# A change to a kernel

A Trainium2 kernel in raw Bass. Each change is traced through the code before it is run; then its result is given, and at the end why.

## The inputs

From the reference program:

~~~python
kernel_name = 'mk_prb_d2_jaxref_r8_9ec310'
~~~

The reference program's inputs, by name, type and shape:

~~~text
L0_attn_x: float32 [2, 1024, 128]
L0_attn_wq: float32 [128, 128]
L0_attn_wk: float32 [128, 128]
L0_attn_wv: float32 [128, 128]
L0_attn_wgq: float32 [128, 64]
L0_attn_wgk: float32 [128, 64]
L0_attn_wgv: float32 [128, 64]
L0_attn_r_out_w: float32 [64, 128]
L0_attn_gate_local_w: float32 [16, 8]
L0_attn_gate_remote_w: float32 [16, 8]
L0_attn_w_out: float32 [128, 128]
L0_ffn_wg: float32 [128, 8]
L0_ffn_w1: float32 [8, 128, 512]
L0_ffn_b1: float32 [8, 512]
L0_ffn_w2: float32 [8, 512, 128]
L0_ffn_b2: float32 [8, 128]
L1_attn_Wq: float32 [128, 128]
L1_attn_bq: float32 [128]
L1_attn_Wk: float32 [128, 128]
L1_attn_bk: float32 [128]
L1_attn_Wv: float32 [128, 128]
L1_attn_bv: float32 [128]
L1_attn_Wo: float32 [128, 128]
L1_attn_bo: float32 [128]
L1_ffn_Wgate: float32 [128, 8]
L1_ffn_bgate: float32 [8]
L1_ffn_W1: float32 [8, 128, 256]
L1_ffn_b1: float32 [8, 256]
L1_ffn_W2: float32 [8, 128, 256]
L1_ffn_b2: float32 [8, 256]
L1_ffn_Wg: float32 [8, 256, 256]
L1_ffn_bg: float32 [8, 256]
L1_ffn_Wl: float32 [8, 256, 256]
L1_ffn_bl: float32 [8, 256]
L1_ffn_W3: float32 [8, 256, 128]
L1_ffn_b3: float32 [8, 128]
~~~

## The kernel

This version passes the check below. Parts that the changes do not touch are left out, as marked.

~~~python
from contextlib import ExitStack
import numpy as np
import concourse.bass as bass
from concourse import mybir
F32 = mybir.dt.float32
BF16 = mybir.dt.bfloat16
I32 = mybir.dt.int32
U32 = mybir.dt.uint32
ALU = mybir.AluOpType
ACT = mybir.ActivationFunctionType
X = mybir.AxisListType.X
P = 128
B, S = 2, 1024
N = B * S
T = N // P
E = 8
WIN = 32
NLAT = 64
CH = 256
NCH = S // CH
NC = B * NCH
NB = CH // WIN
NP2 = NB // 2
UL, UG = NP2, CH // P
U = UL + UG
NU = NC * U
HD = 8
HG = 4
LH = 8
# ... lines 30 to 36 stand in the diff
NEG = -1e30
F0 = 512
CAP = N // E
J0 = E * CAP // P
F1 = 256
J1 = 2 * N // P + E - 1
W12, WGL, W3 = 2 * F1, 4 * F1, 2 * P
# ... lines 44 to 50 stand in the diff
at = 128 * len(WEIGHTS)
for name, width in (("wgq", 64), ("wgk", 64), ("wgv", 64), ("wg", 8), ("Wgate", 8), ("glw", 1), ("grw", 1), ("bq", 1)):
    COL[name] = at
    at += width
NW = at
CF = {}
at = 0
for name, width in (("ident", 128), ("heads", 128), ("heads_hgd", 128), ("mine", 4), ("mine_u", 4), ("gk_head", 8), ("rep8", 8), ("rep4", 4), ("rep2", 2), ("later", 64), ("head", P // 8), ("iota_e", 8), ("iota_j", J1),
                    ("trash0", J0), ("trash1", J1), ("reset", 128), ("thresholds", 16), ("thresholds_one", E), ("row_high", 1), ("row_low", T), ("part", 1)):
    CF[name] = at
    at += width
NCF = at
CB = {}
at = 0
for name, width in (("before", 128), ("not_after", 128), ("ones", 128), ("iota", 128), ("spread", 128), ("local", 512), ("first", 512)):
    CB[name] = at
    at += width
NCB = at
def constants():
    p = np.arange(P)
    f = {"ident": np.eye(P), "heads": p[:, None] // HD == p[None] // HD}
    c = np.arange(P)
    head_of = 4 * (c // 8 % 4) + c // 32
    f["heads_hgd"] = p[:, None] // HD == head_of[None]
    f["mine"] = (p[:, None] // HD % 4 == np.arange(4)[None]) / np.sqrt(np.float32(HD))
    f["mine_u"] = p[:, None] // 32 == np.arange(4)[None]
    f["gk_head"] = (p[:, None] // HD == np.arange(LH)[None]) * (NLAT / S / np.sqrt(np.float32(HD)))
    for r in (8, 4, 2):
        f[f"rep{r}"] = (p[:, None] // (P // r) == np.arange(r)[None]) * (NLAT / S)
    f["later"] = np.where(np.arange(64)[None] > p[:, None] - 64, NEG, 0)
    f["head"] = p[:, None] // HD == np.arange(P // HD)[None]
    f["iota_e"] = np.broadcast_to(np.arange(E), (P, E))
    f["iota_j"] = np.broadcast_to(np.arange(J1), (P, J1))
    f["trash0"] = N + P * np.arange(J0)[None] + p[:, None]
    f["trash1"] = 1 + 2 * N + P * np.arange(J1)[None] + p[:, None]
    f["reset"] = np.broadcast_to(np.arange(P) % T != 0, (P, P))
    f["thresholds"] = np.broadcast_to(P * np.arange(16), (P, 16))
    f["thresholds_one"] = np.ones((P, E))
    n = np.arange(2 * T)[None]
    f["row_high"] = 1 + p[:, None]
    f["row_low"] = np.broadcast_to(n[:, 0:T], (P, T))
    f["part"] = p[:, None]
    b = {"before": p[:, None] < p[None], "not_after": np.where(p[:, None] < p[None], 0, -1), "ones": np.ones((P, P)), "iota": np.broadcast_to(p, (P, P))}
    i = p[:, None] % WIN
    b["spread"] = p[:, None] == p[None] % WIN
    j = np.arange(64)[None]
    local = (j > i) & (j <= i + WIN)
    b["local"] = np.where(np.tile(local, (1, 8)), 0, NEG)
    b["first"] = np.where(np.tile(np.concatenate([local & (j >= WIN), local], 1), (1, 4)), 0, NEG)
    cf, cb = np.zeros((P, NCF), np.float32), np.zeros((P, NCB), mybir.dt.np(BF16))
    for src, dst, cols in ((f, cf, CF), (b, cb, CB)):
        for k, v in src.items():
            dst[:, cols[k]:cols[k] + v.shape[1]] = v
    return cf, cb
class Steps:
    def __init__(self, eng, sem):
        self.eng, self.sem, self.n, self.base = eng, sem, 0, 0
    def __call__(self, ins):
        self.mark(ins)
        self.wait()
    def mark(self, ins):
        ins.then_inc(self.sem, 1)
        self.n += 1
    def wait(self, back=0):
        self.eng.wait_ge(self.sem, self.base + (self.n - back))
def tile_turns(eng, step):
    for i in range(J1 + 4):
        step(0, i, True)
def expert_reader(eng, te):
    loaded = {}
    def expert_of(q, k):
        key = (id(q), k)
        if key not in loaded:
            loaded[key] = (q, eng.value_load(te[0:1, bass.ds(4 * q + k, 1)], min_val=0, max_val=E - 1))
        return loaded[key][1]
    return expert_of
def program(nc, ins, out):
    ctx = ExitStack()
    def sb(name, shape, dt=F32):
        return ctx.enter_context(nc.sbuf_tensor(name, shape, dt))
# ... lines 131 to 137 left out
    with ctx:
# ... lines 139 to 234 left out
        dve_own, pool_own = sem("dve_own"), sem("pool_own")
        s_to, s_kneg, s_qneg, s_ids, s_gated, s_added = (sem(n) for n in ("scatter_rows", "k_clipped", "q_clipped", "parts_in_slots", "y0_gated", "y0_added"))
# ... lines 237 to 249 left out
        s_att, s_attT, s_near, s_rrem, s_remt, s_remT, s_rem, s_mixr, s_mix, s_proj, s_x1 = (sem(n) for n in (
# ... lines 251 to 351 left out
        def _(pool):
# ... lines 353 to 420 left out
            def add_rows(n, i):
# ... lines 422 to 425 left out
                pool.wait_ge(s_x1, n - 1)
                pool.tensor_tensor(x[:, tiles_, :], x[:, tiles_, :], xn[:, tiles_, :], ALU.add).then_inc(s_added, 1)
            windows(0)
            split_heads(0)
            for n in range(NC):
# ... lines 431 to 436 left out
                if n in (BACK, BACK + 1):
                    for i in range(2 * (n - BACK), 2 * (n - BACK) + 2):
                        add_rows(n, i)
                if n == FFN0_AFTER - 1:
# ... lines 441 to 444 left out
                if n == FFN0_AFTER:
# ... lines 446 to 514 left out
        def _(act):
# ... lines 516 to 616 left out
            for n in range(NC):
# ... lines 618 to 652 left out
                if n == FFN0_AFTER:
# ... lines 654 to 725 left out
        def _(pe):
# ... lines 727 to 787 left out
            def queries(n):
                if n:
                    pe.wait_ge(s_vd, 2 * n)
                if n == FFN0_AFTER + 2:
# ... lines 792 to 887 left out
            def experts():
                g = U * (FFN0_AFTER + 1)
# ... lines 890 to 892 left out
                for e in range(E):
                    pe.wait_ge(s_we[e % NWE], 32 * (e // NWE + 1))
                    pe.wait_ge(s_xgT, e + 1)
                    for f in range(4):
                        if e == 0 and f < 2:
                            pe.wait_ge(s_exp, g - 1 + f)
                        if e == 0 and f >= 2:
                            pe.wait_ge(s_or, UG * FFN0_AFTER + f - 1)
# ... lines 901 to 908 left out
                    else:
                        pe.wait_ge(s_vd, 2 * FFN0_AFTER + 4)
                        pe.wait_ge(s_x1, FFN0_AFTER)
# ... lines 912 to 942 left out
            for n in range(NC):
                more = n + 1 < NC
                g = U * n
                if n != FFN0_AFTER + 1:
# ... lines 947 to 952 left out
                if n >= 2:
                    pe.wait_ge(s_x1, n - 1)
# ... lines 955 to 963 left out
                if n and n != FFN0_AFTER + 1:
# ... lines 965 to 1007 left out
                if n == 1:
                    pe.wait_ge(s_x1, 1)
                    inverse()
                if n == FFN0_AFTER:
# ... lines 1012 to 1020 left out
            pe.wait_ge(s_x1, NC - 1)
# ... lines 1022 to 1125 left out
        def _(dve):
# ... lines 1127 to 1268 left out
                dve.tensor_copy(lg[:].rearrange("p t e -> p (t e)"), bank[5][:, 0:T * E]).then_inc(s_lgread, 1)
                dve.wait_ge(s_lgread, 1)
                best(m1, id1, oh)
                tt(ta[:], lg[:], over_e(m1[:]), ALU.subtract)
                dve.sem_inc(s_gin, 1)
                count(oh)
            def place():
                dve.wait_ge(s_gexp, 1)
                reduce(esum[:], tb[:], ALU.add)
                own(dve.reciprocal(gate[:], esum[:]))
                own_position(oh, own_pos[:])
                ts(keep[:], own_pos[:], float(CAP), ALU.is_lt)
                tt(gate[:], gate[:], keep[:], ALU.mult)
                stt(slot[:, 0, :], id1[:], float(CAP), own_pos[:], ALU.mult, ALU.add)
                ts(keep[:], keep[:], float(-2 * N), ALU.mult, float(2 * N), ALU.add)
                tt(slot[:, 0, :], slot[:, 0, :], keep[:], ALU.add)
            dve.wait_ge(s_zero, 7)
            att = att_flat.rearrange("p (g d) -> p g d", d=HD)
            def sums(n):
                b, at = n // NCH, n % NCH
                src = xnT[:, b, WIN + CH * at:WIN + CH * at + CH].rearrange("p (n k) -> p n k", k=S // NLAT)
                own(dve.tensor_reduce(sumT[:, b, 16 * at:16 * at + 16], src, X, ALU.add))
                reps = REPS[at]
                if n:
                    dve.wait_ge(s_k, n + 1)
                dve.tensor_copy(sumR[:].rearrange("p (r n) -> p r n", r=reps),
                                sumT[:, b, 0:P // reps].unsqueeze(1).broadcast_to([P, reps, P // reps])).then_inc(s_sum, 1)
            def shift(g):
                n, u = divmod(g, U)
                parts, each = (8, 64) if u < UL else (LH, P // REPS[n % NCH])
                s3 = bank[g % 2][:, 0:parts * each].rearrange("p (b j) -> p b j", j=each)
                dve.wait_ge(s_S, g + 1)
                dve.tensor_reduce(rmax[:, g % 2, :], s3, X, ALU.max).then_inc(s_max, 1)
                dve.wait_ge(s_max, g + 1)
                if g >= 2:
                    dve.wait_ge(s_tr, g - 1)
                dve.tensor_tensor(shifted[:, g % 2, 0:parts * each].rearrange("p (b j) -> p b j", j=each), s3,
                                  rmax[:, g % 2, :].unsqueeze(2).broadcast_to([P, parts, each]), ALU.subtract).then_inc(s_sub, 1)
            def local_out(n):
                dve.wait_ge(s_ol, UL * n + UL)
                own(dve.reciprocal(rsum[:], oall[:, :, 32]))
                for hh in range(HG):
                    rows = slice(32 * hh, 32 * hh + 32)
                    last = dve.tensor_tensor(att[rows], oall[rows, :, HD * hh:HD * hh + HD], rsum[rows].unsqueeze(2).broadcast_to([32, NB * 4, HD]), ALU.mult)
                last.then_inc(s_att, 1)
                dve.wait_ge(s_att, n + 1)
                dve.transpose(attT_flat, att_flat).then_inc(s_attT, 1)
            def remote_out(n, t):
                g, reps = U * n + UL + t, REPS[n % NCH]
                dve.wait_ge(s_pv, g + 1)
                o = bank[4 + g % 2][:, 0:P * LH // reps].rearrange("p (g x) -> p g x", x=P)[:, :, 0:9 * reps].rearrange("p g (r o) -> p g r o", o=9)
                if n or t:
                    dve.wait_ge(s_or, UG * n + t)
                dve.reciprocal(rrem[:].rearrange("p (g r) -> p g r", r=reps), o[:, :, :, HD]).then_inc(s_rrem, 1)
                dve.wait_ge(s_rrem, UG * n + t + 1)
                if t == 0 and n:
                    dve.wait_ge(s_remt, n)
                to = remn[:].rearrange("p (h s d) -> p h s d", s=4, d=HD)[:, :, 2 * t:2 * t + 2, :].rearrange("p h g d -> p g h d")
                sums_ = rrem[:].rearrange("p (g h) -> p g h", g=2)
                for a in range(2):
                    if reps == 8:
                        v_ = o[:, 0, 4 * a:4 * a + 4, 0:HD]
                    elif reps == 4:
                        v_ = o[:, a, :, 0:HD]
                    else:
                        v_ = o[:, 2 * a:2 * a + 2, :, 0:HD]
                    to_, s_ = to[:, a], sums_[:, a]
                    if reps == 2:
                        to_, s_ = to_.rearrange("p (g r) d -> p g r d", r=2), s_.rearrange("p (g r) -> p g r", r=2)
                    last = dve.tensor_tensor(to_, v_, s_.unsqueeze(len(v_.shape) - 1).broadcast_to(list(v_.shape)), ALU.mult)
                last.then_inc(s_or, 1)
            def near_part(n):
                dve.wait_ge(s_attT, n + 1)
                dve.wait_ge(s_tg, n + 1)
                dve.scalar_tensor_tensor(near[:], tg[:, n % 2, 0, :], 1.0, attT_flat, ALU.add, ALU.mult).then_inc(s_near, 1)
            def mixed(n):
                dve.wait_ge(s_rem, n + 1)
                dve.scalar_tensor_tensor(mix[:], tg[:, n % 2, 1, :], 1.0, bank[7][:, 0:CH], ALU.add, ALU.mult).then_inc(s_mixr, 1)
                dve.wait_ge(s_mixr, n + 1)
                dve.wait_ge(s_near, n + 1)
# ... lines 1349 to 1356 stand in the diff
                for j in range(J0):
                    e, s = divmod(j, 2)
                    dve.wait_ge(s_y, j + 1)
                    dve.tensor_tensor(rows0[:, j, :], bank[6 + s][:, 0:P], b2e[:, e % NWE, :], ALU.add).then_inc(s_ysb, 1)
            dve.wait_ge(s_xTs, 4)
            sums(0)
            shift(0)
            shift(1)
            for n in range(NC):
                more = n + 1 < NC
                g = U * n
                if n == FFN0_AFTER + 1:
                    remote_out(n - 1, 0)
                    remote_out(n - 1, 1)
                    experts()
                shift(g + 2)
                if n == 0:
                    choose_expert()
                elif n != FFN0_AFTER + 1:
                    remote_out(n - 1, 0)
                shift(g + 3)
                if n and n != FFN0_AFTER + 1:
                    remote_out(n - 1, 1)
                if n == 1:
                    one_hot_slots(5)
                shift(g + 4)
                if n:
                    near_part(n - 1)
                else:
                    positions()
                if n == 1:
                    one_hot_slots(10, 5)
                shift(g + 5)
                if n:
                    mixed(n - 1)
                else:
                    place()
                if n == 1:
                    one_hot_slots(T, 10)
                if n == BACK + 1:
                    spread(slice(0, 8))
                if n == NC - 1:
                    dve.wait_ge(s_x1, NC - 2)
                    statistics(range(8, 12))
                    spread(slice(8, 12))
                if more:
                    shift(g + 6)
                    sums(n + 1)
                if n == 0:
                    slot_factors(0, T, J0)
                if more:
                    shift(g + 7)
                if n:
                    onto_stream(n - 1)
                if n == BACK:
                    dve.wait_ge(s_added, 2)
                    statistics(range(0, 8))
                if n == 1:
                    invert()
                local_out(n)
            dve.wait_ge(s_x1, NC - 1)
            statistics(range(12, 14))
            remote_out(NC - 1, 0)
            remote_out(NC - 1, 1)
            first, rest = slice(0, 8), slice(8, 16)
            dve.wait_ge(s_lg, 2)
            read_logits(first, bank[6])
            dve.wait_ge(s_lgread, 2)
            near_part(NC - 1)
            best(m1, id1, oh, first)
            mixed(NC - 1)
            onto_stream(NC - 1)
            dve.wait_ge(s_x1, NC)
            statistics(range(14, 16))
            spread(slice(12, 16))
            for t in (12, 14):
                last = dve.tensor_scalar(xn[:, t, :], x[:, t, :], mv[:, t, 0:1], rstd[:, t:t + 1], ALU.subtract, ALU.mult)
            last.then_inc(s_xn, 1)
            second_best(first)
            dve.wait_ge(s_lg, 3)
            read_logits(rest, bank[5])
            dve.wait_ge(s_lgread, 3)
            best(m1, id1, oh, rest)
            second_best(rest)
            own(dve.tensor_tensor(chosen_bf[:].rearrange("p e t -> p t e"), oh, oh2, ALU.add))
            own(dve.tensor_tensor_scan(upto_bf[:].rearrange("p e t -> p (e t)"), c("reset", P),
                                       chosen_bf[:].rearrange("p e t -> p (e t)"), 0.0, ALU.mult, ALU.add))
            dve.sem_inc(s_cnt, 1)
            tt(e21[:], m2[:], m1[:], ALU.subtract)
            dve.sem_inc(s_gin, 1)
            dve.wait_ge(s_pos, 2)
            tt(over[:], bank[7][:, P:P + E].unsqueeze(2).broadcast_to([P, E, 16]), c("thresholds", 16).unsqueeze(1).broadcast_to([P, E, 16]), ALU.is_gt)
            reduce(tiles[:], over[:], ALU.add)
            own(dve.tensor_tensor_scan(tiles_end[:], c("thresholds_one", E), tiles[:], 0.0, ALU.mult, ALU.add))
            tt(base[:], tiles_end[:], tiles[:], ALU.subtract)
            stt(pos[:], base[:].unsqueeze(2).broadcast_to([P, E, T]), float(P), bank[7][:, 0:P].rearrange("p (e t) -> p e t", t=T), ALU.mult, ALU.add)
            tt(placed[:], ohs[:], pos[:].rearrange("p e t -> p t e").unsqueeze(1).broadcast_to([P, 2, T, E]), ALU.mult)
            shape = [P, J1, E - 1]
            tt(passed[:], c("iota_j", J1).unsqueeze(2).broadcast_to(shape), tiles_end[:, 0:E - 1].unsqueeze(1).broadcast_to(shape), ALU.is_ge)
            reduce(te_f[:], passed[:], ALU.add)
            dve.tensor_copy(te[:], te_f[:]).then_inc(s_te, 1)
            reduce(slot[:], placed[:], ALU.add)
            slot_factors(1, 2 * T, J1)
            tokens_at_slots()
            sources()
            def query_sum(i):
                dve.wait_ge(s_qe, i + 1)
                q_ = qf[:, 512 * i:512 * i + 512]
                dve.tensor_tensor(q_, q_, qe[:, 512 * i:512 * i + 512], ALU.add).then_inc(s_qf, 1)
            for b_ in range(B):
                sums_ = bank[2 + b_]
                dve.wait_ge(s_kvsum, 8 * b_ + 8)
                own(dve.tensor_copy(ksum[:, b_:b_ + 1], sums_[:, P:P + 1]))
                stt(kvx[:, b_, 0:P], rows1[:, P:2 * P], ksum[:, b_:b_ + 1], sums_[:, 0:P], ALU.mult, ALU.add)
                own.mark(dve.tensor_tensor(kvx[:, b_, 0:P], kvx[:, b_, 0:P], c("heads", P), ALU.mult))
                own(dve.tensor_scalar(kvx[:, b_, P:], c("head", NH), ksum[:, b_:b_ + 1], None, ALU.mult))
                dve.sem_inc(s_kvx, 1)
                if b_ == 0:
                    query_sum(0)
            targets()
            def normalised(j):
                dve.wait_ge(s_num, j + 1)
                num = num_bank[:, 0:2 * (P + NH)].rearrange("p (t c) -> p t c", t=2)
                ts(den[:].rearrange("p (t h) -> p t h", t=2), num[:, :, P:], 1e-6, ALU.max)
                own(dve.reciprocal(rden[:], den[:]))
                if j:
                    dve.wait_ge(s_aTt, j)
                for t in range(2):
                    last = dve.tensor_tensor(at1[:, P * t:P * t + P].rearrange("p (h d) -> p h d", d=HD),
                                             num[:, t, 0:P].rearrange("p (h d) -> p h d", d=HD),
                                             rden[:, NH * t:NH * t + NH].unsqueeze(2).broadcast_to([P, NH, HD]), ALU.mult)
                last.then_inc(s_at, 1)
            def attention_added(j):
                dve.wait_ge(s_o1, j + 1)
                xs = x[:, 2 * j:2 * j + 2, :]
                dve.tensor_tensor(xs, xs, mix_bank[:, 2 * P:].rearrange("p (t d) -> p t d", d=P), ALU.add).then_inc(s_x2, 1)
            dve.wait_ge(s_b3, 16 * E)
            dve.wait_ge(s_bcol, 1)
            expert_of = expert_reader(dve, te)
# ... lines 1496 to 1577 left out
~~~

## The check

Each version is built for the chip and then run in the instruction-level simulator with its race detector on. The run must end, and the outputs must be finite and agree with the reference within bounds. A version can fail by a data race, a semaphore race, a deadlock, NaN or inf, wrong values, a read of memory that it has not written, or a refusal by the build. The simulator fills memory that was never written with NaN and refuses most reads of bytes that still belong to an earlier tile.

## Change 1, to the kernel above

~~~diff
--- before.py
+++ after.py
@@ -30,7 +30,7 @@
 REPS = (8, 4, 2, 2)
 NQ = N // 512
 NPAIR = T // 2
-BACK = 5
+BACK = 4
 WARM = {"values": 3, "start": 8, "turn_x": 2}
 NH = P // HD
 VW = HD + 1
@@ -44,7 +44,7 @@
 BIAS1 = 4 * F1 + P
 WS = W3
 NBC = 4 * F1 // P
-FFN0_AFTER = 3
+FFN0_AFTER = 2
 NWE = 3
 WEIGHTS = ["wq", "wk", "wv", "wout", "rout", "Wq", "Wk", "Wv", "Wo"]
 COL = {name: 128 * i for i, name in enumerate(WEIGHTS)}
@@ -1349,8 +1349,8 @@
                 dve.tensor_tensor(mix[:], mix[:], near[:], ALU.add).then_inc(s_mix, 1)
             def onto_stream(n):
                 dve.wait_ge(s_proj, n + 1)
-                if n >= BACK:
-                    dve.wait_ge(s_added, 4)
+                if n >= BACK - 1:
+                    dve.wait_ge(s_added, 4 if n >= BACK else 2)
                 xs = x[:, 2 * n:2 * n + 2, :]
                 dve.tensor_tensor(xs, xs, bank[7][:, 0:CH].rearrange("p (t d) -> p t d", d=P), ALU.add).then_inc(s_x1, 1)
             def experts():
~~~

### Trace

1. The diff, hunk by hunk.
 - Hunk 1: `BACK` 5 to 4. It moves the Pool `add_rows` calls, `spread(slice(0, 8))`, `statistics(range(0, 8))` and the threshold in `onto_stream`. Buffers: `x`, `xn`, `mv`; semaphores `s_added`, `s_x1`.
 - Hunk 2: `FFN0_AFTER` 3 to 2. It moves the expert block on Pool, ACT, PE and DVE. Semaphores `s_exp`, `s_or`, `s_vd`, `s_x1`, `s_xgT`, `s_we`; banks 6 and 7 among others.
 - Hunk 3: `onto_stream(n)` waits on `s_added` from `n >= BACK - 1`, for 2 at n=3 and for 4 from n=4.

2. Constants: NC=8, U=6, UL=4, UG=2, T=16, CH=256. `onto_stream(k)` writes x tiles 2k and 2k+1 and brings `s_x1` to k+1. It runs in DVE trip k+1, and the last one runs after the loop. No tile changes shape, so space is unchanged.

3. Do the experts' waits still have producers? In PE `experts`, g = 6*3 = 18. `s_exp` is awaited at 17 and 18, which are counts for chunks 0 to 2. `s_or` is awaited at 4+1=5 and 6. DVE trip 3 runs `remote_out(2, 0)` and `remote_out(2, 1)` before `experts()`, and these raise `s_or` to 5 and 6. `s_x1 >= 2` comes from `onto_stream(1)` in DVE trip 2. All three are met. `s_vd >= 8` replaces 10, one chunk less; its increments are left out.

4. Does Pool's earlier block at `n == FFN0_AFTER - 1`, now trip 1, meet `invert()` of DVE trip 1 too early? PE calls `inverse()` in trip 1 after `s_x1 >= 1`, supplied by `onto_stream(0)` in DVE trip 1, ahead of `invert()`. Before `invert()`, DVE also needs chunk 2 scores for `shift(12)` and `shift(13)`. The Pool lines that prepare windows are left out, so a cycle cannot be shown.

5. Can the `s_added` waits deadlock? Pool trip 4 waits `s_x1 >= 3`, supplied by `onto_stream(2)` in DVE trip 3. It then issues two adds, giving `s_added` 2. `onto_stream(3)` in DVE trip 4 waits for that 2. Pool trip 5 waits `s_x1 >= 4`, supplied by `onto_stream(3)`, and `onto_stream(4)` waits for 4. Each link points backwards, so no cycle shows.

6. Do Pool and DVE collide on `x`? The definition of `tiles_` is left out; four adds over 16 tiles suggest four tiles each. Adds 0 and 1 would then cover tiles 0 to 7. `s_x1 >= 3` closes tiles 0 to 5, and tiles 6 and 7 are written by `onto_stream(3)` only after `s_added >= 2`. Adds 2 and 3 precede every write of tiles 8 to 15, since n=4..7 wait for 4. That hazard is closed by hunk 3.

7. Who writes what `statistics(range(0, 8))` reads? The trip `n == BACK` runs `onto_stream(n - 1)`, then `dve.wait_ge(s_added, 2)`, then the statistics. Formerly, in trip 5, the preceding write was `onto_stream(4)` on tiles 8 and 9. Tiles 6 and 7 had been finished before Pool's wait `s_x1 >= 4`, so `s_added >= 2` covered them. Now, in trip 4, the preceding write is `onto_stream(3)`, on tiles 6 and 7 themselves. It begins after `s_added` has reached 2, so the following wait for 2 is already satisfied and orders nothing.

8. Does queue order close it? The Trainium skill's VectorE page says that the pipeline flush does not make a same-engine read after write safe; a semaphore or an intervening DVE op is needed. The printed code follows this: it waits `s_x1` at NC-2, NC-1 and NC before the other three `statistics` calls. No `s_x1 >= 4` wait stands here.

9. Could the body of `statistics` close it? It is left out. If it waits for its own completion after each tile, tile 0's completion would cover the earlier DVE write by the time tile 6 is read. If it batches the tiles with `mark`, nothing does. The explicit waits before the other calls point to a body that relies on its caller.

10. `spread(slice(0, 8))` in trip 5 follows the statistics of trip 4, the same distance as before. `statistics(range(8, 12))` in trip 7 has `s_x1 >= 6`, which covers `onto_stream(4)` and `onto_stream(5)` and, through them, `s_added` 4.

11. Weighing: the expert shift is consistent in the printed waits, and the Pool ordering is repaired by hunk 3. The unordered DVE write and read of x tiles 6 and 7 remains, subject to the unseen body. The forecast is a data race on `x` in trip 4.

Verdict before the run: it fails with a data race (chance of passing: 36 in 100).

### Result

The version failed with a data race.

~~~text
RaceCondition: Single-core race (core 0)
READ(x) without proper synchronization with prior op WRITE(x) which is DVE instruction #267, but this READ is only synchronized with DVE instructions through #265.
Prior Instruction I-7950 : DVE TensorTensor wait:S[y0_added]>=2 out=[dt.float32@x_set+768:[[2048, 128], [1, 256]]] in=[dt.float32@x_set+768:[[2048, 128], [1, 256]], dt.float32@bank7_set:[[512, 128], [1, 256]]] op=AluOpType.add  update:S[x_added]++1
Current Instruction I-7958 : DVE BNStats out=[dt.float32@stats_set+36:[[96, 128], [1, 6]]] in=[dt.float32@x_set+768:[[2048, 128], [1, 128]]]  update:S[dve_own]++1
  Fi
~~~

## Trying a fix

Step 7 found it: DVE #267 is `onto_stream(3)`, whose write at `x_set+768` (tile 6) meets the BNStats read I-7958, ordered only through #265. The message is cut at "Fi". The repair must supply `s_x1 >= 4` before `statistics(range(0, 8))`, the wait step 8 missed.

~~~diff
--- before.py
+++ after.py
@@ -1411,4 +1411,5 @@
                 if n == BACK:
                     dve.wait_ge(s_added, 2)
+                    dve.wait_ge(s_x1, BACK)
                     statistics(range(0, 8))
                 if n == 1:
~~~

In trip 4 `onto_stream(3)` raises `s_x1` to 4 ahead of the new wait on the same queue, so the wait orders tiles 6 and 7 and cannot deadlock; the next increment, from `onto_stream(4)`, comes after it. No space changes. The remaining risk is a second fault in left-out lines of the shifted expert block, which the first race may have hidden; a pass is the likelier outcome. Chance of passing: 77 in 100.

The patched version passed the check.

The pass confirms that the missing order was the fault and that no second one showed; the patched version was not run on a chip. The patch cures it and keeps all three hunks, though no run tested a hunk alone. The reads of tiles 0 to 5 also wait for `onto_stream(3)`, though they do not need it. The neighbouring wait for `s_added` 2 is redundant with or without the patch, because `onto_stream(3)` has already waited for that count on the same queue. The repair did not have to use `s_x1`: a wait on another event ordered after that write would also do. `s_x1` is the count that the other three printed `statistics` calls wait on.

## Why change 1 failed

The rule that decides is that queue order on DVE does not order a read after a write; between them there must be a wait that counts that write's completion or an event ordered after it, or an explicit drain. The message applies it, and the Trainium skill's VectorE page agrees. With `BACK = 5`, Pool's wait for `s_x1` 4 carried that order through `s_added`.

The same page measured that one intervening DVE op removes the staleness. The stats offset 36 = 6·6 suggests reads of tiles 0 to 5 in between, so harm on a chip is unclear; not run.

The trace in hindsight. Step 7 decided it, and step 8 named the wait that was missing.

Step 9 left the body of `statistics` open. The result settles it: no wait inside covers the write before tile 6 is read. Step 6 assumed four tiles per Pool add, since `tiles_` is left out, and step 4 left Pool's windows open; the patched version passed, so neither brings a failure in the simulator. The trace named no second fault, and none showed.

To carry over. When a change moves a read to another loop trip, check which write of the same bytes now stands before it on the same engine, and whether a wait between them counts that write or an event ordered after it. A wait on an event that precedes the write does not order the read after it.
